# A change to a kernel

A Trainium2 kernel in Tile for eight cores. Each change is traced through the code before it is run; then its result is given, and at the end why.

## The inputs

From the reference program:

~~~python
kernel_name = 'mk_prb_d1_jaxref_r8_6d6c79'
~~~

The reference program's inputs, by name, type and shape, before any split over the cores:

~~~text
L0_attn_x: bfloat16 [4, 1024, 128]
L0_attn_in_proj_w: bfloat16 [256, 128]
L0_attn_in_proj_b: bfloat16 [256]
L0_attn_conv_w: bfloat16 [128, 1, 4]
L0_attn_conv_b: bfloat16 [128]
L0_attn_x_proj_w: bfloat16 [96, 128]
L0_attn_x_proj_b: bfloat16 [96]
L0_attn_dt_proj_w: bfloat16 [128, 64]
L0_attn_dt_proj_b: bfloat16 [128]
L0_attn_A_log: bfloat16 [1, 16]
L0_attn_D_param: bfloat16 [128]
L0_attn_out_proj_w: bfloat16 [128, 128]
L0_attn_out_proj_b: bfloat16 [128]
L0_attn_skip_proj_w: bfloat16 [128, 128]
L0_attn_skip_proj_b: bfloat16 [128]
L0_ffn_rms_w: bfloat16 [128]
L0_ffn_gate_w: bfloat16 [8, 128]
L0_ffn_W1: bfloat16 [8, 128, 512]
L0_ffn_b1: bfloat16 [8, 512]
L0_ffn_W2: bfloat16 [8, 512, 128]
L0_ffn_b2: bfloat16 [8, 128]
~~~

## The kernel

This version passes the check below.

~~~python
import numpy as np
import ml_dtypes
import concourse.bass as bass
from concourse import mybir
from concourse.libnrt import CoreAddress, logical_to_physical_core_id, get_dma_mask_from_physical
F32 = mybir.dt.float32
BF = mybir.dt.bfloat16
U32 = mybir.dt.uint32
I32 = mybir.dt.int32
AF = mybir.ActivationFunctionType
ALU = mybir.AluOpType
AX = mybir.AxisListType
ENG = mybir.EngineType
def input_shard_spec():
    return {
        "L0_attn_x": (("core_a", "core_b"), None, None),
        "L0_attn_A_log": (None, "hbm"),
    }
def kernel(tc, ins, outs):
    nc = tc.nc
    V, S, G, T, Y = nc.vector, nc.scalar, nc.gpsimd, nc.tensor, nc.sync
    out = outs[0]
    x = ins["L0_attn_x"]
    NS = 8
    PAD = 3
    NB = 15
    KS = (slice(0, 4), slice(4, 6), slice(6, 8))
    TS = ((0, 512), (512, 256), (768, 256))
    idn = np.eye(128, dtype=np.float32)
    def table(name, a):
        return nc.inline_tensor(np.ascontiguousarray(a).astype(ml_dtypes.bfloat16), name=name)
    sel = np.zeros((128, 2, 16), np.float32)
    for jj in range(2):
        for n in range(8):
            sel[64 + 8 * jj + n, jj, n] = 1.0
            sel[80 + 8 * jj + n, jj, 8 + n] = 1.0
    cmn = np.zeros((128, 4), np.float32)
    for t in range(3):
        for k in range(3 - t):
            cmn[k, t] = 1.0
    half01 = np.zeros((128, 128), np.float32)
    half01[0:2, :] = 0.5
    rep = lambda v: np.tile(np.asarray(v, np.float32)[None, :], (128, 1))
    tabA = table("tabA", np.concatenate([idn, sel.reshape(128, 32), cmn], axis=1))
    tabB = table("tabB", np.concatenate([np.triu(np.ones((128, 128)), 1), np.ones((128, 128)), rep(8 - np.arange(8)), rep(64 * np.arange(8)), rep(np.arange(16)), 0.5 * idn, half01, idn, 0 * idn, idn], axis=1))
    with (
        tc.sbuf_pool(name="cst", bufs=1) as cst,
        tc.sbuf_pool(name="big", bufs=1) as big,
        tc.sbuf_pool(name="wk", bufs=2) as wk,
        tc.psum_pool(name="pm", bufs=3) as pm,
        tc.psum_pool(name="ph", bufs=2) as ph,
        tc.psum_pool(name="pacc", bufs=1) as pacc,
        tc.manual_schedule(),
    ):
        xa = big.tile([128, 8, 128], BF, name="xa")
        w_in = cst.tile([128, 2, 128], BF, name="w_in")
        tA = cst.tile([128, 164], BF, name="tA")
        cw = cst.tile([128, 4], BF, name="cw")
        vec = cst.tile([128, 6], BF, name="vec")
        wx = cst.tile([96, 129], BF, name="wx")
        w_dt = cst.tile([128, 64], BF, name="w_dt")
        alog = cst.tile([128, NS], BF, name="alog")
        gw = cst.tile([8, 128], BF, name="gw")
        rmsb = cst.tile([8, 128], BF, name="rmsb")
        tB = cst.tile([128, 928], BF, name="tB")
        w_os = cst.tile([128, 2, 128], BF, name="w_os")
        brow = cst.tile([128, 128], BF, name="brow")
        b1p = cst.tile([128, 512], BF, name="b1p")
        b2p = cst.tile([128, 128], BF, name="b2p")
        W1 = big.tile([128, 8, 512], BF, name="W1")
        W2 = big.tile([128, 8, 512], BF, name="W2")
        col = lambda a: a.rearrange("(p o) -> p o", o=1)
        row = lambda a: a.rearrange("(o p) -> o p", o=1)
        Y.dma_start(out=xa[:, 0:4, :], in_=x[0, 0:512, :].rearrange("(p k) d -> p k d", k=4))
        S.dma_start(out=w_in[:], in_=ins["L0_attn_in_proj_w"].rearrange("(a p) d -> p a d", p=128))
        S.dma_start(out=cw[:], in_=ins["L0_attn_conv_w"].rearrange("d a k -> d (a k)"))
        Y.dma_start(out=xa[:, 4:6, :], in_=x[0, 512:768, :].rearrange("(p k) d -> p k d", k=2))
        S.dma_start(out=tA[:], in_=tabA[:, :])
        Y.dma_start(out=xa[:, 6:8, :], in_=x[0, 768:1024, :].rearrange("(p k) d -> p k d", k=2))
        Y.dma_start(out=vec[:, 0:2], in_=ins["L0_attn_in_proj_b"].rearrange("(a p) -> p a", p=128))
        Y.dma_start(out=vec[:, 2:3], in_=col(ins["L0_attn_conv_b"]))
        Y.dma_start(out=wx[:, 0:128], in_=ins["L0_attn_x_proj_w"][:, :])
        Y.dma_start(out=wx[:, 128:129], in_=col(ins["L0_attn_x_proj_b"]))
        Y.dma_start(out=w_dt[:], in_=ins["L0_attn_dt_proj_w"][:, :])
        Y.dma_start(out=vec[:, 3:4], in_=col(ins["L0_attn_dt_proj_b"]))
        Y.dma_start(out=gw[:], in_=ins["L0_ffn_gate_w"][:, :])
        Y.dma_start(out=rmsb[:], in_=ins["L0_ffn_rms_w"][:].partition_broadcast(8))
        Y.dma_start(out=tB[:], in_=tabB[:, :])
        Y.dma_start(out=alog[:], in_=ins["L0_attn_A_log"].rearrange("a n -> (a n)").partition_broadcast(128))
        Y.dma_start(out=vec[:, 4:5], in_=col(ins["L0_attn_D_param"]))
        Y.dma_start(out=vec[:, 5:6], in_=col(ins["L0_ffn_rms_w"]))
        ident = tA[:, 0:128]
        selt = tA[0:96, 128:160].rearrange("p (j n) -> p j n", j=2)
        cm = tA[0:3, 160:163]
        ustr, onesm, rv, m64, i16 = tB[:, 0:128], tB[:, 128:256], tB[:, 256:264], tB[:, 264:272], tB[:, 272:288]
        ihalf, h01 = tB[:, 288:416], tB[:, 416:544]
        t3 = tB[:, 544:928].rearrange("p (a m) -> p a m", a=3)
        S.preload_act_table_set("silu_and_others")
        wz = cst.tile([128, 512], BF, name="wz")
        V.memset(wz[:], 0.0)
        jt = T.partition_id() % 2
        jv = V.partition_id() % 2
        jg = G.partition_id() % 2
        pwarm = pm.tile([128, 512], F32, name="pwarm", tag="m")
        for _ in range(8):
            T.matmul(out=pwarm[:], lhsT=wz[:, 0:128], rhs=wz[:], start=True, stop=True)
        xnT = big.tile([128, PAD + 1024], BF, name="xnT")
        G.memset(xnT[:, 0:PAD], 0.0)
        G.memset(brow[:], 0.0)
        G.memset(b1p[:], 0.0)
        G.memset(b2p[:], 0.0)
        io = cst.tile([128, 64 * NB], F32, name="io")
        G.iota(io[:], pattern=[[1, 64 * NB]], base=0, channel_multiplier=0, allow_small_or_imprecise_dtypes=True)
        pidx = cst.tile([128, 1], F32, name="pidx")
        G.iota(pidx[:], pattern=[[0, 1]], base=0, channel_multiplier=1, allow_small_or_imprecise_dtypes=True)
        mv = cst.tile([128, 8, 2], F32, name="mv")
        rs = cst.tile([128, 8], F32, name="rs")
        nmr = cst.tile([128, 8], F32, name="nmr")
        mhalf = cst.tile([128, 8], F32, name="mhalf")
        G.memset(mhalf[:], -0.5)
        xn = big.tile([128, 8, 128], BF, name="xn")
        cwf = cst.tile([128, 4], F32, name="cwf")
        vecf = cst.tile([128, 6], F32, name="vecf")
        def stats(h):
            st = wk.tile([128, 4, 6], F32, name=f"st{h}", tag="st")
            for q in range(4):
                V.bn_stats(out=st[:, q, :], in_=xa[:, 4 * h + q, :])
            for q in range(4):
                V.bn_aggr(out=mv[:, 4 * h + q, :], in_=st[:, q, :])
            sl = slice(4 * h, 4 * h + 4)
            V.tensor_scalar(out=rs[:, sl], in0=mv[:, sl, 1], scalar1=1e-5, scalar2=None, op0=ALU.add)
            G.tensor_tensor(out=rs[:, sl], in0=rs[:, sl], in1=mhalf[:, 0:4], op=ALU.pow)
        def normalize(h, acts):
            sl = slice(4 * h, 4 * h + 4)
            V.scalar_tensor_tensor(out=nmr[:, sl], in0=mv[:, sl, 0], scalar=-1.0, in1=rs[:, sl], op0=ALU.mult, op1=ALU.mult)
            pt = pm.tile([128, 4, 128], BF, name=f"pt{h}", tag="m")
            for q in range(4):
                i = 4 * h + q
                if q in acts:
                    S.activation(out=xn[:, i, :], in_=xa[:, i, :], func=AF.Identity, scale=rs[:, i:i + 1], bias=nmr[:, i:i + 1])
                else:
                    V.tensor_scalar(out=xn[:, i, :], in0=xa[:, i, :], scalar1=mv[:, i, 0:1], scalar2=rs[:, i:i + 1], op0=ALU.subtract, op1=ALU.mult)
            for q in range(4):
                T.transpose(out=pt[:, q, :], in_=xn[:, 4 * h + q, :], identity=ident)
            return pt
        wk4 = cst.tile([128, 4, 128], BF, name="wk4")
        wT = cst.tile([128, 5, 128], BF, name="wT")
        V.tensor_copy(out=cwf[:], in_=cw[:])
        for k in range(4):
            S.activation(out=wk4[:, k, :], in_=w_in[:, 0, :], func=AF.Copy, scale=cwf[:, k:k + 1])
        pw = pm.tile([128, 6, 128], BF, name="pw", tag="m")
        for k in range(4):
            T.transpose(out=pw[:, k, :], in_=wk4[:, k, :], identity=ident)
        T.transpose(out=pw[:, 4, :], in_=w_in[:, 1, :], identity=ident)
        stats(0)
        stats(1)
        V.tensor_copy(out=vecf[:, 0:3], in_=vec[:, 0:3])
        nbw = cst.tile([128, 3], BF, name="nbw")
        V.tensor_scalar(out=nbw[:], in0=cwf[:, 0:3], scalar1=vecf[:, 0:1], scalar2=-1.0, op0=ALU.mult, op1=ALU.mult)
        pt0 = normalize(0, (3,))
        cs = cst.tile([128, 1], F32, name="cs")
        V.reduce_sum(out=cs[:], in_=cwf[:], axis=AX.X)
        T.transpose(out=pw[0:3, 5, :], in_=nbw[:, :], identity=ident)
        S.copy(out=wT[:], in_=pw[:, 0:5, :])
        bconv = cst.tile([128, 1], F32, name="bconv")
        V.scalar_tensor_tensor(out=bconv[:], in0=cs[:], scalar=vecf[:, 0:1], in1=vecf[:, 2:3], op0=ALU.mult, op1=ALU.add)
        xo = xnT[:, PAD:PAD + 512].rearrange("d (p k) -> d k p", k=4)
        V.tensor_copy(out=xo[:, 0:2, :], in_=pt0[:, 0:2, :])
        S.copy(out=xo[:, 2:4, :], in_=pt0[:, 2:4, :])
        nbT = cst.tile([3, 128], BF, name="nbT")
        V.tensor_copy(out=nbT[:], in_=pw[0:3, 5, :])
        xc = big.tile([128, 1024], BF, name="xc")
        sres = big.tile([128, 1024], BF, name="sres")
        dl = big.tile([128, 1024], F32, name="dl")
        u = big.tile([128, 1024], BF, name="u")
        def conv(h):
            b = PAD + 512 * h
            z = pm.tile([128, 512], F32, name=f"z{h}", tag="m")
            for k in range(4):
                T.matmul(out=z[:], lhsT=wT[:, k, :], rhs=xnT[:, b - 3 + k:b + 509 + k], start=(k == 0), stop=(k == 3 and h == 1))
            if h == 0:
                T.matmul(out=z[:, 0:3], lhsT=nbT[:], rhs=cm, start=False, stop=True)
            S.activation(out=xc[:, 512 * h:512 * h + 512], in_=z[:], func=AF.Silu, bias=bconv[:, 0:1])
        def resid(h):
            b = PAD + 512 * h
            prs = pm.tile([128, 512], F32, name=f"prs{h}", tag="m")
            T.matmul(out=prs[:], lhsT=wT[:, 4, :], rhs=xnT[:, b:b + 512], start=True, stop=True)
            S.activation(out=sres[:, 512 * h:512 * h + 512], in_=prs[:], func=AF.Silu, bias=vecf[:, 1:2])
        pq = ph.tile([128, 512], F32, name="pq", tag="hp")
        pqb = ph.tile([128, 1024], BF, name="pqb", tag="hp")
        wbT = cst.tile([128, 16], BF, name="wbT")
        bbc = cst.tile([16, 1], F32, name="bbc")
        wdT = cst.tile([64, 128], BF, name="wdT")
        wcT = cst.tile([128, 128], BF, name="wcT")
        bdt = cst.tile([128, 1], F32, name="bdt")
        sj = selt[:, bass.ds(jt, 1), :].rearrange("p o n -> p (o n)")
        T.transpose(out=pqb[0:64, 0:128], in_=w_dt[:, :], identity=ident)
        T.matmul(out=pq[:, 0:16], lhsT=wx[:, 0:128], rhs=sj, start=True, stop=True)
        T.matmul(out=pq[0:16, 16:17], lhsT=sj, rhs=wx[:, 128:129], start=True, stop=True)
        V.tensor_copy(out=wdT[:], in_=pqb[0:64, 0:128])
        V.tensor_copy(out=wbT[:], in_=pq[:, 0:16])
        V.tensor_copy(out=bbc[:], in_=pq[0:16, 16:17])
        pt1 = normalize(1, (3,))
        conv(0)
        T.matmul(out=pq[:, 32:160], lhsT=wx[0:64, 0:128], rhs=wdT[:], start=True, stop=True)
        T.matmul(out=pq[:, 160:161], lhsT=wdT[:], rhs=wx[0:64, 128:129], start=True, stop=True)
        for c in (1, 2):
            t0, L = TS[c]
            V.tensor_copy(out=xnT[:, PAD + t0:PAD + t0 + L].rearrange("d (p k) -> d k p", k=2), in_=pt1[:, 2 * c - 2:2 * c, :])
        gf = cst.tile([8, 128], F32, name="gf")
        gm = cst.tile([8, 1], F32, name="gm")
        ghl = cst.tile([8, 2, 128], BF, name="ghl")
        V.tensor_tensor(out=gf[:], in0=gw[:], in1=rmsb[:], op=ALU.mult)
        V.tensor_copy(out=vecf[:, 3:6], in_=vec[:, 3:6])
        V.reduce_sum(out=gm[:], in_=gf[:], axis=AX.X)
        V.tensor_copy(out=wcT[:], in_=pq[:, 32:160])
        V.tensor_scalar(out=gm[:], in0=gm[:], scalar1=1.0 / 128, scalar2=None, op0=ALU.mult)
        V.tensor_tensor(out=bdt[:], in0=pq[:, 160:161], in1=vecf[:, 3:4], op=ALU.add)
        V.tensor_scalar(out=gf[:], in0=gf[:], scalar1=gm[:, 0:1], scalar2=None, op0=ALU.subtract)
        bcd = nc.dram_tensor("bcd", [2, 16, 512], BF)
        bcs = big.tile([128, 16, 1024], BF, name="bcs")
        bcv = [cst.tile([16, 512], BF, name=f"bcv{h}") for h in range(2)]
        def rows(h):
            pb = pm.tile([16, 512], F32, name=f"pb{h}", tag="m")
            T.matmul(out=pb[:], lhsT=wbT[:], rhs=xc[:, 512 * h:512 * h + 512], start=True, stop=True)
            V.tensor_scalar(out=bcv[h][:], in0=pb[:], scalar1=bbc[:, 0:1], scalar2=None, op0=ALU.add)
            Y.dma_start(out=bcd[h, :, :], in_=bcv[h][:])
            for n0 in (0, 8, 4, 12):
                Y.dma_start(out=bcs[:, n0:n0 + 4, 512 * h:512 * h + 512], in_=bcd[h, n0:n0 + 4, :].partition_broadcast(128))
        ptx = pm.tile([128, 5, 128], BF, name="ptx", tag="m")
        for k in range(4):
            T.transpose(out=ptx[:, k, :], in_=xa[:, bass.ds(4 * jt + k, 1), :].rearrange("p o d -> p (o d)"), identity=ident)
        V.tensor_copy(out=ghl[:, 0, :], in_=gf[:])
        V.tensor_tensor(out=ghl[:, 1, :], in0=gf[:], in1=ghl[:, 0, :], op=ALU.subtract)
        resid(0)
        conv(1)
        for h in range(2):
            Y.dma_start(out=W1[:, 4 * h:4 * h + 4, :], in_=ins["L0_ffn_W1"][4 * h:4 * h + 4, :, :].rearrange("e d f -> d e f"))
        for i in range(2):
            T.transpose(out=ptx[:, 4, 8 * i:8 * i + 8], in_=ghl[:, i, :], identity=ident[0:8, 0:8])
        rows(0)
        xrT = big.tile([128, 4, 128], BF, name="xrT")
        V.tensor_copy(out=xrT[:], in_=ptx[:, 0:4, :])
        gT = cst.tile([128, 16], BF, name="gT")
        V.tensor_copy(out=gT[:], in_=ptx[:, 4, 0:16])
        resid(1)
        rows(1)
        def softplus(h):
            pdt = pm.tile([128, 512], F32, name=f"pdt{h}", tag="m")
            T.matmul(out=pdt[:], lhsT=wcT[:], rhs=xc[:, 512 * h:512 * h + 512], start=True, stop=True)
            S.activation(out=dl[:, 512 * h:512 * h + 512], in_=pdt[:], func=AF.Softplus, bias=bdt[:, 0:1])
        softplus(0)
        softplus(1)
        for h in range(2):
            Y.dma_start(out=W2[:, 4 * h:4 * h + 4, :], in_=ins["L0_ffn_W2"][4 * h:4 * h + 4, :, :].rearrange("e (p a) d -> p e (a d)", a=4))
        Y.dma_start(out=b1p[0:8, :], in_=ins["L0_ffn_b1"][:, :])
        Y.dma_start(out=b2p[0:8, :], in_=ins["L0_ffn_b2"][:, :])
        Y.dma_start(out=w_os[:, 0, :], in_=ins["L0_attn_out_proj_w"][:, :])
        Y.dma_start(out=w_os[:, 1, :], in_=ins["L0_attn_skip_proj_w"][:, :])
        Y.dma_start(out=brow[0:1, :], in_=row(ins["L0_attn_out_proj_b"]))
        Y.dma_start(out=brow[1:2, :], in_=row(ins["L0_attn_skip_proj_b"]))
        aneg = cst.tile([128, NS], F32, name="aneg")
        S.activation(out=aneg[:], in_=alog[:], func=AF.Exp)
        G.tensor_scalar(out=aneg[:], in0=aneg[:], scalar1=-1.0, scalar2=None, op0=ALU.mult)
        a = big.tile([128, NS, 1024], F32, name="a")
        def decay(n, h):
            sl = slice(512 * h, 512 * h + 512)
            S.activation(out=a[:, n, sl], in_=dl[:, sl], func=AF.Exp, scale=aneg[:, n:n + 1])
        ms = cst.tile([128, 8], F32, name="ms")
        G.tensor_tensor(out=ms[:], in0=rs[:], in1=rs[:], op=ALU.mult)
        G.tensor_tensor(out=ms[:], in0=ms[:], in1=mv[:, :, 1], op=ALU.mult)
        r2 = cst.tile([128, 8], F32, name="r2")
        G.tensor_scalar(out=r2[:], in0=ms[:], scalar1=1e-6, scalar2=None, op0=ALU.add)
        G.tensor_tensor(out=r2[:], in0=r2[:], in1=mhalf[:], op=ALU.pow)
        own = bass.ds(4 * jg, 4)
        rf = cst.tile([128, 4], F32, name="rf")
        G.tensor_tensor(out=rf[:], in0=rs[:, own], in1=r2[:, own], op=ALU.mult)
        xnr = big.tile([128, 4, 128], BF, name="xnr")
        G.tensor_tensor(out=xnr[:], in0=xn[:, own, :], in1=r2[:, own].unsqueeze(2).broadcast_to([128, 4, 128]), op=ALU.mult)
        pg = pm.tile([128, 4, 8], F32, name="pg", tag="m")
        for k in range(4):
            for i in range(2):
                T.matmul(out=pg[:, k, :], lhsT=xrT[:, k, :], rhs=gT[:, 8 * i:8 * i + 8], start=(i == 0), stop=(i == 1))
        lg = cst.tile([128, 4, 8], F32, name="lg")
        V.tensor_copy(out=lg[:], in_=pg[:])
        mx = cst.tile([128, 4], F32, name="mx")
        V.reduce_max(out=mx[:], in_=lg[:], axis=AX.X)
        b8 = lambda t: t[:].unsqueeze(2).broadcast_to([128, 4, 8])
        oh = cst.tile([128, 4, 8], F32, name="oh")
        rvb = rv.unsqueeze(1).broadcast_to([128, 4, 8])
        V.tensor_tensor(out=oh[:], in0=lg[:], in1=b8(mx), op=ALU.is_equal)
        V.tensor_tensor(out=lg[:], in0=lg[:], in1=b8(mx), op=ALU.subtract)
        V.tensor_tensor(out=oh[:], in0=oh[:], in1=rvb, op=ALU.mult)
        G.tensor_tensor(out=lg[:], in0=lg[:], in1=b8(rf), op=ALU.mult)
        m2 = cst.tile([128, 4], F32, name="m2")
        V.reduce_max(out=m2[:], in_=oh[:], axis=AX.X)
        ohb = cst.tile([128, 4, 8], BF, name="ohb")
        V.tensor_tensor(out=ohb[:], in0=rvb, in1=b8(m2), op=ALU.is_equal)
        pr = pm.tile([128, 5, 8], F32, name="pr", tag="m")
        T.matmul(out=pr[:], lhsT=wz[:, 0:128], rhs=wz[:, 0:40], start=True, stop=False)
        T.matmul(out=pr[:, 0:4, :], lhsT=ustr, rhs=ohb[:], start=False, stop=False)
        for g in range(4):
            T.matmul(out=pr[:, g + 1:5, :], lhsT=onesm, rhs=ohb[:, g:g + 1, :].broadcast_to([128, 4 - g, 8]), start=False, stop=(g == 3))
        V.tensor_tensor(out=u[:, 0:512], in0=dl[:, 0:512], in1=xc[:, 0:512], op=ALU.mult)
        nbm = cst.tile([128, 8, 8], F32, name="nbm")
        V.tensor_tensor(out=nbm[:], in0=pr[:, 4, :].unsqueeze(2).broadcast_to([128, 8, 8]), in1=m64.unsqueeze(1).broadcast_to([128, 8, 8]), op=ALU.is_gt)
        nb = cst.tile([128, 8], F32, name="nb")
        V.reduce_sum(out=nb[:], in_=nbm[:], axis=AX.X)
        ci = cst.tile([128, 8], F32, name="ci")
        V.tensor_tensor_scan(out=ci[:], data0=onesm[:, 0:8], data1=nb[:], initial=0.0, op0=ALU.mult, op1=ALU.add)
        bex = cst.tile([128, 8], F32, name="bex")
        V.tensor_tensor(out=bex[:], in0=ci[:], in1=nb[:], op=ALU.subtract)
        cmp = cst.tile([128, 16, 8], F32, name="cmp")
        V.tensor_tensor(out=cmp[:], in0=i16.unsqueeze(2).broadcast_to([128, 16, 8]), in1=ci[:].unsqueeze(1).broadcast_to([128, 16, 8]), op=ALU.is_ge)
        ps = cst.tile([128, 4, 8], F32, name="ps")
        V.scalar_tensor_tensor(out=ps[:], in0=bex[:].unsqueeze(1).broadcast_to([128, 4, 8]), scalar=64.0, in1=pr[:, 0:4, :], op0=ALU.mult, op1=ALU.add)
        eb = cst.tile([128, 16], F32, name="eb")
        V.reduce_sum(out=eb[:], in_=cmp[:], axis=AX.X)
        V.tensor_tensor(out=ps[:], in0=ps[:], in1=ohb[:], op=ALU.mult)
        ebi = cst.tile([128, 16], I32, name="ebi")
        V.tensor_scalar(out=ebi[:], in0=eb[:], scalar1=7.0, scalar2=None, op0=ALU.min)
        pos = cst.tile([128, 4], F32, name="pos")
        V.reduce_sum(out=pos[:], in_=ps[:], axis=AX.X)
        ohs = cst.tile([128, 16], BF, name="ohs")
        V.tensor_scalar(out=ohs[:], in0=eb[:], scalar1=7.0, scalar2=pidx[:, 0:1], op0=ALU.min, op1=ALU.is_equal)
        posi = cst.tile([128, 4], I32, name="posi")
        G.tensor_copy(out=posi[:], in_=pos[:])
        P = big.tile([128, 4, 64 * NB], BF, name="P")
        for g in range(4):
            V.tensor_scalar(out=P[:, g, :], in0=io[:], scalar1=pos[:, g:g + 1], scalar2=None, op0=ALU.is_equal)
        V.tensor_tensor(out=u[:, 512:1024], in0=dl[:, 512:1024], in1=xc[:, 512:1024], op=ALU.mult)
        for n in range(4):
            decay(n, 0)
        S.activation(out=lg[:], in_=lg[:], func=AF.Exp)
        HB = ((0, 8), (8, 7))
        xg = big.tile([128, 64 * NB], BF, name="xg")
        for b0, nbk in HB:
            sl = slice(64 * b0, 64 * (b0 + nbk))
            pxg = ph.tile([128, 64 * nbk], F32, name=f"pxg{b0}", tag="hp")
            for g in range(4):
                T.matmul(out=pxg[:], lhsT=xnr[:, g, :], rhs=P[:, g, sl], start=(g == 0), stop=(g == 3))
            S.activation(out=xg[:, sl], in_=pxg[:], func=AF.Copy, scale=vecf[:, 5:6])
        for n in range(4, 8):
            decay(n, 0)
        for n in range(8):
            decay(n, 1)
        _, ev = nc.values_load_multi_w_load_instructions(ebi[0:1, 0:NB], engines=[ENG.PE], min_val=0, max_val=7, skip_runtime_bounds_check_because="clamped to 7 by the min above")
        W1v = W1[:].rearrange("d e (p a) -> d e a p", a=4)
        b1v = b1p[:].rearrange("e (p a) -> e a p", a=4)
        hsb = big.tile([128, 4, 64 * NB], BF, name="hsb")
        ysb = big.tile([64, 16, 128], BF, name="ysb")
        y2d = nc.dram_tensor("y2d", [64 * NB, 128], BF)
        def up(hf, q):
            b0, nbk = HB[hf]
            hp = ph.tile([128, 64 * nbk], F32, name="hp", tag="hp")
            T.matmul(out=hp[:], lhsT=b1v[:, q, :], rhs=ohs[:, b0:b0 + nbk].unsqueeze(2).broadcast_to([128, nbk, 64]), start=True, stop=False)
            for b in range(nbk):
                T.matmul(out=hp[:, 64 * b:64 * b + 64], lhsT=W1v[:, bass.ds(ev[b0 + b], 1), q, :].rearrange("d o p -> d (o p)"), rhs=xg[:, 64 * (b0 + b):64 * (b0 + b + 1)], start=False, stop=(b == nbk - 1))
            S.activation(out=hsb[:, q, 64 * b0:64 * (b0 + nbk)], in_=hp[:], func=AF.Silu)
        y2s = {}
        def down(b):
            i, k = b // 4, b % 4
            if k == 0:
                y2s[i] = pacc.tile([64, 4, 128], F32, name=f"y2{i}", tag=f"y2{i % 2}")
            o = y2s[i][:, k, :]
            T.matmul(out=o, lhsT=ohs[:, b:b + 1].broadcast_to([128, 64]), rhs=b2p[:], start=True, stop=False)
            for q in range(4):
                T.matmul(out=o, lhsT=hsb[:, q, 64 * b:64 * b + 64], rhs=W2[:, bass.ds(ev[b], 1), 128 * q:128 * q + 128].rearrange("f o d -> f (o d)"), start=False, stop=(q == 3))
            if k == 3 or b == NB - 1:
                S.copy(out=ysb[:, 4 * i:4 * i + k + 1, :], in_=y2s[i][:, 0:k + 1, :])
                Y.dma_start(out=y2d[256 * i:256 * i + 64 * (k + 1), :].rearrange("(g p) d -> p g d", p=64), in_=ysb[:, 4 * i:4 * i + k + 1, :])
        ffn_units = [lambda q=q: up(0, q) for q in range(4)]
        for q in range(4):
            ffn_units += [lambda q=q: up(1, q), lambda q=q: down(2 * q), lambda q=q: down(2 * q + 1)]
        ffn_units += [lambda b=b: down(b) for b in range(8, NB)]
        dbu = big.tile([128, NS, 1024], BF, name="dbu")
        hst = big.tile([128, NS, 1024], BF, name="hst")
        diagD = cst.tile([128, 128], BF, name="diagD")
        got = big.tile([128, 8, 1024], BF, name="got")
        send = big.tile([128, 8, 128], BF, name="send")
        groups = [(0, 0, 2), (0, 2, 4), (0, 4, 6), (0, 6, 8), (1, 0, 4), (1, 4, 8), (2, 0, 4), (2, 4, 6), (2, 6, 8)]
        def pre(c, n0, n1, e):
            t0, L = TS[c]
            sl = slice(t0, t0 + L)
            ub = u[:, sl].unsqueeze(1).broadcast_to([128, n1 - n0, L])
            e.tensor_tensor(out=dbu[:, n0:n1, sl], in0=bcs[:, n0:n1, sl], in1=ub, op=ALU.mult)
        def scan(c, n0, n1, yp):
            t0, L = TS[c]
            for n in range(n0, n1):
                init = 0.0 if c == 0 else hst[:, n, t0 - 1:t0]
                V.tensor_tensor_scan(out=hst[:, n, t0:t0 + L], data0=a[:, n, t0:t0 + L], data1=dbu[:, n, t0:t0 + L], initial=init, op0=ALU.mult, op1=ALU.add)
            yc = wk.tile([128, n1 - n0, L], BF, name="yc", tag="yc", bufs=3)
            V.tensor_tensor(out=yc[:], in0=hst[:, n0:n1, t0:t0 + L], in1=bcs[:, 8 + n0:8 + n1, t0:t0 + L], op=ALU.mult)
            for n in range(n0, n1):
                T.matmul(out=yp[:], lhsT=ident, rhs=yc[:, n - n0, :], start=False, stop=(n == NS - 1))
        def y0(c):
            t0, L = TS[c]
            yp = pacc.tile([128, L], F32, name=f"yp{c}", tag="yp")
            T.matmul(out=yp[:], lhsT=diagD[:], rhs=xc[:, t0:t0 + L], start=True, stop=False)
            return yp
        def gated(c, yp):
            t0, L = TS[c]
            yg = cst.tile([128, L], BF, name=f"yg{c}")
            V.tensor_tensor(out=yg[:], in0=yp[:], in1=sres[:, t0:t0 + L], op=ALU.mult)
            return yg
        G.tensor_scalar(out=diagD[:], in0=ihalf, scalar1=vecf[:, 4:5], scalar2=None, op0=ALU.mult)
        pw2 = pm.tile([128, 2, 128], BF, name="pw2", tag="m")
        wT2 = cst.tile([128, 2, 128], BF, name="wT2")
        pool_pre = {(0, 4), (0, 6), (1, 0), (1, 4), (2, 0)}
        pre(*groups[0], V)
        pre(*groups[1], V)
        G.memset(got[:, :, 0:512].bitcast(U32), 0)
        for g in groups:
            if g[0:2] in pool_pre:
                pre(*g, G)
        G.memset(got[:, :, 512:1024].bitcast(U32), 0)
        yps, ygs = {}, {}
        for s, (c, n0, n1) in enumerate(groups):
            if s + 2 < len(groups) and groups[s + 2][0:2] not in pool_pre:
                pre(*groups[s + 2], V)
            if n0 == 0:
                if c:
                    ygs[c - 1] = gated(c - 1, yps[c - 1])
                yps[c] = y0(c)
            scan(c, n0, n1, yps[c])
            if s == 1:
                for i in range(2):
                    T.transpose(out=pw2[:, i, :], in_=w_os[:, i, :], identity=ident)
                V.tensor_copy(out=wT2[:, 0, :], in_=pw2[:, 0, :])
                V.tensor_scalar(out=wT2[:, 1, :], in0=pw2[:, 1, :], scalar1=0.5, scalar2=None, op0=ALU.mult)
            if s >= 2:
                for _ in range(3):
                    if ffn_units:
                        ffn_units.pop(0)()
        for f in ffn_units:
            f()
        sm = cst.tile([128, 4], F32, name="sm")
        V.reduce_sum(out=sm[:], in_=lg[:], axis=AX.X)
        V.reciprocal(out=sm[:], in_=sm[:])
        ffg = big.tile([128, 4, 128], BF, name="ffg")
        ffm = big.tile([128, 4, 128], BF, name="ffm")
        for g in range(4):
            G.indirect_dma_start(out=ffg[:, g, :], out_offset=None, in_=y2d[:, :], in_offset=bass.IndirectOffsetOnAxis(ap=posi[:, g:g + 1], axis=0))
        G.tensor_tensor(out=ffm[:], in0=ffg[:], in1=sm[:].unsqueeze(2).broadcast_to([128, 4, 128]), op=ALU.mult)
        ygs[2] = gated(2, yps[2])
        for c in range(3):
            t0, L = TS[c]
            sl = KS[c]
            K = sl.stop - sl.start
            xk = xnT[:, PAD + t0:PAD + t0 + L].rearrange("d (p k) -> d k p", k=K)
            yk = ygs[c][:].rearrange("d (p k) -> d k p", k=K)
            po = pm.tile([128, K, 128], F32, name="po", tag="m")
            T.matmul(out=po[:], lhsT=ihalf, rhs=xa[:, sl, :], start=True, stop=False)
            T.matmul(out=po[:], lhsT=h01, rhs=brow[:].unsqueeze(1).broadcast_to([128, K, 128]), start=False, stop=False)
            mc = t3[:, bass.ds(jt + (1 if c else 0), 1), :].rearrange("p o m -> p (o m)")
            for k in range(K):
                T.matmul(out=po[:, k, :], lhsT=xk[:, k, :], rhs=wT2[:, 1, :], start=False, stop=False)
            for k in range(K):
                T.matmul(out=po[:, k, :], lhsT=yk[:, k, :], rhs=wT2[:, 0, :], start=False, stop=False)
            g0 = sl.start % 4
            T.matmul(out=po[:], lhsT=mc, rhs=ffm[:, g0:g0 + K, :], start=False, stop=True)
            V.tensor_copy(out=send[:, sl, :], in_=po[:])
        with tc.collective(replica_groups=[list(range(8))], shared_outs=[got[:]], sems=3) as cc:
            for c in range(3):
                gs = slice(128 * KS[c].start, 128 * KS[c].stop)
                for arm in tc.SwitchCoreId([ENG.Pool], n=128):
                    r = arm.logical % 8
                    if r != 0:
                        tgt = logical_to_physical_core_id(arm.logical - r, 0)
                        ca = CoreAddress.from_physical(tgt)
                        mask = get_dma_mask_from_physical(arm.pa.phys, tgt)
                        cc.remote_dma(got[:, r, gs], send[:, KS[c], :].rearrange("p k d -> p (k d)"), remote_sem=cc.sems[c], pid=ca.pnc, routing_id=ca.rid, dma_engine_mask=mask)
                    else:
                        cc.wait_entry_barrier(synchronizes=[got[:, :, gs]])
                        cc.wait_inc(cc.sems[c], 3 * 16 + 4 * 8, acquire=[got[:, :, gs]])
        for c in range(3):
            sl = KS[c]
            K = sl.stop - sl.start
            gs = slice(128 * sl.start, 128 * sl.stop)
            fin = cst.tile([128, 4, K * 128], BF, name=f"fin{c}")
            V.tensor_tensor(out=fin[:, 0, :], in0=send[:, sl, :].rearrange("p k d -> p (k d)"), in1=got[:, 1, gs], op=ALU.add)
            gv = got[:, :, gs].rearrange("p (b h) t -> p b h t", h=2)
            V.tensor_tensor(out=fin[:, 1:4, :], in0=gv[:, 1:4, 0, :], in1=gv[:, 1:4, 1, :], op=ALU.add)
            t0 = TS[c][0]
            Y.dma_start(out=out[:, t0:t0 + 128 * K, :].rearrange("b (p k) d -> p b (k d)", k=K), in_=fin[:])
~~~

## The check

Each version is built for the chip and then run in the instruction-level simulator with its race detector on. The run must end, and the outputs must be finite and agree with the reference within bounds. A version can fail by a data race, a semaphore race, a deadlock, NaN or inf, wrong values, a read of memory that it has not written, or a refusal by the build. The simulator fills memory that was never written with NaN and refuses most reads of bytes that still belong to an earlier tile. Tile gives a tile its slot at its first write; tiles of one tag take their slots in the order in which the code first writes them, while other ready work may be reordered; a deadlock over slots is found when the kernel is built.

## Change 1, to the kernel above

~~~diff
--- before.py
+++ after.py
@@ -47,9 +47,9 @@
         tc.sbuf_pool(name="cst", bufs=1) as cst,
         tc.sbuf_pool(name="big", bufs=1) as big,
         tc.sbuf_pool(name="wk", bufs=2) as wk,
-        tc.psum_pool(name="pm", bufs=3) as pm,
+        tc.psum_pool(name="pm", bufs=4) as pm,
         tc.psum_pool(name="ph", bufs=2) as ph,
-        tc.psum_pool(name="pacc", bufs=1) as pacc,
+        tc.psum_pool(name="pacc", bufs=2) as pacc,
         tc.manual_schedule(),
     ):
         xa = big.tile([128, 8, 128], BF, name="xa")
@@ -73,22 +73,26 @@
         row = lambda a: a.rearrange("(o p) -> o p", o=1)
         Y.dma_start(out=xa[:, 0:4, :], in_=x[0, 0:512, :].rearrange("(p k) d -> p k d", k=4))
         S.dma_start(out=w_in[:], in_=ins["L0_attn_in_proj_w"].rearrange("(a p) d -> p a d", p=128))
+        S.dma_start(out=tA[:], in_=tabA[:, :])
         S.dma_start(out=cw[:], in_=ins["L0_attn_conv_w"].rearrange("d a k -> d (a k)"))
         Y.dma_start(out=xa[:, 4:6, :], in_=x[0, 512:768, :].rearrange("(p k) d -> p k d", k=2))
-        S.dma_start(out=tA[:], in_=tabA[:, :])
         Y.dma_start(out=xa[:, 6:8, :], in_=x[0, 768:1024, :].rearrange("(p k) d -> p k d", k=2))
         Y.dma_start(out=vec[:, 0:2], in_=ins["L0_attn_in_proj_b"].rearrange("(a p) -> p a", p=128))
         Y.dma_start(out=vec[:, 2:3], in_=col(ins["L0_attn_conv_b"]))
+        Y.dma_start(out=gw[:], in_=ins["L0_ffn_gate_w"][:, :])
+        Y.dma_start(out=rmsb[:], in_=ins["L0_ffn_rms_w"][:].partition_broadcast(8))
         Y.dma_start(out=wx[:, 0:128], in_=ins["L0_attn_x_proj_w"][:, :])
         Y.dma_start(out=wx[:, 128:129], in_=col(ins["L0_attn_x_proj_b"]))
         Y.dma_start(out=w_dt[:], in_=ins["L0_attn_dt_proj_w"][:, :])
         Y.dma_start(out=vec[:, 3:4], in_=col(ins["L0_attn_dt_proj_b"]))
-        Y.dma_start(out=gw[:], in_=ins["L0_ffn_gate_w"][:, :])
-        Y.dma_start(out=rmsb[:], in_=ins["L0_ffn_rms_w"][:].partition_broadcast(8))
+        Y.dma_start(out=vec[:, 4:5], in_=col(ins["L0_attn_D_param"]))
+        Y.dma_start(out=vec[:, 5:6], in_=col(ins["L0_ffn_rms_w"]))
         Y.dma_start(out=tB[:], in_=tabB[:, :])
         Y.dma_start(out=alog[:], in_=ins["L0_attn_A_log"].rearrange("a n -> (a n)").partition_broadcast(128))
-        Y.dma_start(out=vec[:, 4:5], in_=col(ins["L0_attn_D_param"]))
-        Y.dma_start(out=vec[:, 5:6], in_=col(ins["L0_ffn_rms_w"]))
+        Y.dma_start(out=w_os[:, 0, :], in_=ins["L0_attn_out_proj_w"][:, :])
+        Y.dma_start(out=w_os[:, 1, :], in_=ins["L0_attn_skip_proj_w"][:, :])
+        Y.dma_start(out=brow[0:1, :], in_=row(ins["L0_attn_out_proj_b"]))
+        Y.dma_start(out=brow[1:2, :], in_=row(ins["L0_attn_skip_proj_b"]))
         ident = tA[:, 0:128]
         selt = tA[0:96, 128:160].rearrange("p (j n) -> p j n", j=2)
         cm = tA[0:3, 160:163]
@@ -145,34 +149,16 @@
             return pt
         wk4 = cst.tile([128, 4, 128], BF, name="wk4")
         wT = cst.tile([128, 5, 128], BF, name="wT")
-        V.tensor_copy(out=cwf[:], in_=cw[:])
-        for k in range(4):
-            S.activation(out=wk4[:, k, :], in_=w_in[:, 0, :], func=AF.Copy, scale=cwf[:, k:k + 1])
-        pw = pm.tile([128, 6, 128], BF, name="pw", tag="m")
-        for k in range(4):
-            T.transpose(out=pw[:, k, :], in_=wk4[:, k, :], identity=ident)
-        T.transpose(out=pw[:, 4, :], in_=w_in[:, 1, :], identity=ident)
-        stats(0)
-        stats(1)
-        V.tensor_copy(out=vecf[:, 0:3], in_=vec[:, 0:3])
-        nbw = cst.tile([128, 3], BF, name="nbw")
-        V.tensor_scalar(out=nbw[:], in0=cwf[:, 0:3], scalar1=vecf[:, 0:1], scalar2=-1.0, op0=ALU.mult, op1=ALU.mult)
-        pt0 = normalize(0, (3,))
-        cs = cst.tile([128, 1], F32, name="cs")
-        V.reduce_sum(out=cs[:], in_=cwf[:], axis=AX.X)
-        T.transpose(out=pw[0:3, 5, :], in_=nbw[:, :], identity=ident)
-        S.copy(out=wT[:], in_=pw[:, 0:5, :])
-        bconv = cst.tile([128, 1], F32, name="bconv")
-        V.scalar_tensor_tensor(out=bconv[:], in0=cs[:], scalar=vecf[:, 0:1], in1=vecf[:, 2:3], op0=ALU.mult, op1=ALU.add)
-        xo = xnT[:, PAD:PAD + 512].rearrange("d (p k) -> d k p", k=4)
-        V.tensor_copy(out=xo[:, 0:2, :], in_=pt0[:, 0:2, :])
-        S.copy(out=xo[:, 2:4, :], in_=pt0[:, 2:4, :])
-        nbT = cst.tile([3, 128], BF, name="nbT")
-        V.tensor_copy(out=nbT[:], in_=pw[0:3, 5, :])
+        xrT = big.tile([128, 4, 128], BF, name="xrT")
         xc = big.tile([128, 1024], BF, name="xc")
         sres = big.tile([128, 1024], BF, name="sres")
         dl = big.tile([128, 1024], F32, name="dl")
         u = big.tile([128, 1024], BF, name="u")
+        pt = {}
+        def warm(n):
+            w = pm.tile([128, 512], F32, name="warm", tag="m")
+            for _ in range(n):
+                T.matmul(out=w[:], lhsT=wz[:, 0:128], rhs=wz[:], start=True, stop=True)
         def conv(h):
             b = PAD + 512 * h
             z = pm.tile([128, 512], F32, name=f"z{h}", tag="m")
@@ -186,6 +172,50 @@
             prs = pm.tile([128, 512], F32, name=f"prs{h}", tag="m")
             T.matmul(out=prs[:], lhsT=wT[:, 4, :], rhs=xnT[:, b:b + 512], start=True, stop=True)
             S.activation(out=sres[:, 512 * h:512 * h + 512], in_=prs[:], func=AF.Silu, bias=vecf[:, 1:2])
+        bcd = nc.dram_tensor("bcd", [2, 16, 512], BF)
+        bcs = big.tile([128, 16, 1024], BF, name="bcs")
+        bcv = [cst.tile([16, 512], BF, name=f"bcv{h}") for h in range(2)]
+        def rows(h):
+            pb = pm.tile([16, 512], F32, name=f"pb{h}", tag="m")
+            T.matmul(out=pb[:], lhsT=wbT[:], rhs=xc[:, 512 * h:512 * h + 512], start=True, stop=True)
+            V.tensor_scalar(out=bcv[h][:], in0=pb[:], scalar1=bbc[:, 0:1], scalar2=None, op0=ALU.add)
+            Y.dma_start(out=bcd[h, :, :], in_=bcv[h][:])
+            for n0 in (0, 8, 4, 12):
+                Y.dma_start(out=bcs[:, n0:n0 + 4, 512 * h:512 * h + 512], in_=bcd[h, n0:n0 + 4, :].partition_broadcast(128))
+        def softplus(h):
+            pdt = pm.tile([128, 512], F32, name=f"pdt{h}", tag="m")
+            T.matmul(out=pdt[:], lhsT=wcT[:], rhs=xc[:, 512 * h:512 * h + 512], start=True, stop=True)
+            S.activation(out=dl[:, 512 * h:512 * h + 512], in_=pdt[:], func=AF.Softplus, bias=bdt[:, 0:1])
+        ptx = pm.tile([128, 5, 128], BF, name="ptx", tag="m")
+        for k in range(4):
+            T.transpose(out=ptx[:, k, :], in_=xa[:, bass.ds(4 * jt + k, 1), :].rearrange("p o d -> p (o d)"), identity=ident)
+        stats(0)
+        V.tensor_copy(out=cwf[:], in_=cw[:])
+        for k in range(4):
+            S.activation(out=wk4[:, k, :], in_=w_in[:, 0, :], func=AF.Copy, scale=cwf[:, k:k + 1])
+        pw = pm.tile([128, 6, 128], BF, name="pw", tag="m")
+        T.transpose(out=pw[:, 4, :], in_=w_in[:, 1, :], identity=ident)
+        for k in range(4):
+            T.transpose(out=pw[:, k, :], in_=wk4[:, k, :], identity=ident)
+        stats(1)
+        pt[0] = normalize(0, (3,))
+        S.copy(out=wT[:], in_=pw[:, 0:5, :])
+        V.tensor_copy(out=vecf[:, 0:3], in_=vec[:, 0:3])
+        cs = cst.tile([128, 1], F32, name="cs")
+        V.reduce_sum(out=cs[:], in_=cwf[:], axis=AX.X)
+        nbw = cst.tile([128, 3], BF, name="nbw")
+        V.tensor_scalar(out=nbw[:], in0=cwf[:, 0:3], scalar1=vecf[:, 0:1], scalar2=-1.0, op0=ALU.mult, op1=ALU.mult)
+        bconv = cst.tile([128, 1], F32, name="bconv")
+        V.scalar_tensor_tensor(out=bconv[:], in0=cs[:], scalar=vecf[:, 0:1], in1=vecf[:, 2:3], op0=ALU.mult, op1=ALU.add)
+        T.transpose(out=pw[0:3, 5, :], in_=nbw[:, :], identity=ident)
+        xo = xnT[:, PAD:PAD + 512].rearrange("d (p k) -> d k p", k=4)
+        V.tensor_copy(out=xo[:, 0:2, :], in_=pt[0][:, 0:2, :])
+        S.copy(out=xo[:, 2:4, :], in_=pt[0][:, 2:4, :])
+        nbT = cst.tile([3, 128], BF, name="nbT")
+        V.tensor_copy(out=nbT[:], in_=pw[0:3, 5, :])
+        warm(2)
+        conv(0)
+        pt[1] = normalize(1, (3,))
         pq = ph.tile([128, 512], F32, name="pq", tag="hp")
         pqb = ph.tile([128, 1024], BF, name="pqb", tag="hp")
         wbT = cst.tile([128, 16], BF, name="wbT")
@@ -200,68 +230,41 @@
         V.tensor_copy(out=wdT[:], in_=pqb[0:64, 0:128])
         V.tensor_copy(out=wbT[:], in_=pq[:, 0:16])
         V.tensor_copy(out=bbc[:], in_=pq[0:16, 16:17])
-        pt1 = normalize(1, (3,))
-        conv(0)
         T.matmul(out=pq[:, 32:160], lhsT=wx[0:64, 0:128], rhs=wdT[:], start=True, stop=True)
         T.matmul(out=pq[:, 160:161], lhsT=wdT[:], rhs=wx[0:64, 128:129], start=True, stop=True)
-        for c in (1, 2):
-            t0, L = TS[c]
-            V.tensor_copy(out=xnT[:, PAD + t0:PAD + t0 + L].rearrange("d (p k) -> d k p", k=2), in_=pt1[:, 2 * c - 2:2 * c, :])
+        for c, e in ((1, V.tensor_copy), (2, S.copy)):
+            t0, L = TS[c]
+            e(out=xnT[:, PAD + t0:PAD + t0 + L].rearrange("d (p k) -> d k p", k=2), in_=pt[1][:, 2 * c - 2:2 * c, :])
+        V.tensor_copy(out=vecf[:, 3:6], in_=vec[:, 3:6])
+        V.tensor_copy(out=wcT[:], in_=pq[:, 32:160])
+        V.tensor_tensor(out=bdt[:], in0=pq[:, 160:161], in1=vecf[:, 3:4], op=ALU.add)
+        rows(0)
+        for h in range(2):
+            Y.dma_start(out=W1[:, 4 * h:4 * h + 4, :], in_=ins["L0_ffn_W1"][4 * h:4 * h + 4, :, :].rearrange("e d f -> d e f"))
+        conv(1)
         gf = cst.tile([8, 128], F32, name="gf")
         gm = cst.tile([8, 1], F32, name="gm")
         ghl = cst.tile([8, 2, 128], BF, name="ghl")
         V.tensor_tensor(out=gf[:], in0=gw[:], in1=rmsb[:], op=ALU.mult)
-        V.tensor_copy(out=vecf[:, 3:6], in_=vec[:, 3:6])
         V.reduce_sum(out=gm[:], in_=gf[:], axis=AX.X)
-        V.tensor_copy(out=wcT[:], in_=pq[:, 32:160])
         V.tensor_scalar(out=gm[:], in0=gm[:], scalar1=1.0 / 128, scalar2=None, op0=ALU.mult)
-        V.tensor_tensor(out=bdt[:], in0=pq[:, 160:161], in1=vecf[:, 3:4], op=ALU.add)
         V.tensor_scalar(out=gf[:], in0=gf[:], scalar1=gm[:, 0:1], scalar2=None, op0=ALU.subtract)
-        bcd = nc.dram_tensor("bcd", [2, 16, 512], BF)
-        bcs = big.tile([128, 16, 1024], BF, name="bcs")
-        bcv = [cst.tile([16, 512], BF, name=f"bcv{h}") for h in range(2)]
-        def rows(h):
-            pb = pm.tile([16, 512], F32, name=f"pb{h}", tag="m")
-            T.matmul(out=pb[:], lhsT=wbT[:], rhs=xc[:, 512 * h:512 * h + 512], start=True, stop=True)
-            V.tensor_scalar(out=bcv[h][:], in0=pb[:], scalar1=bbc[:, 0:1], scalar2=None, op0=ALU.add)
-            Y.dma_start(out=bcd[h, :, :], in_=bcv[h][:])
-            for n0 in (0, 8, 4, 12):
-                Y.dma_start(out=bcs[:, n0:n0 + 4, 512 * h:512 * h + 512], in_=bcd[h, n0:n0 + 4, :].partition_broadcast(128))
-        ptx = pm.tile([128, 5, 128], BF, name="ptx", tag="m")
-        for k in range(4):
-            T.transpose(out=ptx[:, k, :], in_=xa[:, bass.ds(4 * jt + k, 1), :].rearrange("p o d -> p (o d)"), identity=ident)
         V.tensor_copy(out=ghl[:, 0, :], in_=gf[:])
+        V.tensor_copy(out=xrT[:], in_=ptx[:, 0:4, :])
         V.tensor_tensor(out=ghl[:, 1, :], in0=gf[:], in1=ghl[:, 0, :], op=ALU.subtract)
-        resid(0)
-        conv(1)
-        for h in range(2):
-            Y.dma_start(out=W1[:, 4 * h:4 * h + 4, :], in_=ins["L0_ffn_W1"][4 * h:4 * h + 4, :, :].rearrange("e d f -> d e f"))
         for i in range(2):
             T.transpose(out=ptx[:, 4, 8 * i:8 * i + 8], in_=ghl[:, i, :], identity=ident[0:8, 0:8])
-        rows(0)
-        xrT = big.tile([128, 4, 128], BF, name="xrT")
-        V.tensor_copy(out=xrT[:], in_=ptx[:, 0:4, :])
         gT = cst.tile([128, 16], BF, name="gT")
         V.tensor_copy(out=gT[:], in_=ptx[:, 4, 0:16])
-        resid(1)
-        rows(1)
-        def softplus(h):
-            pdt = pm.tile([128, 512], F32, name=f"pdt{h}", tag="m")
-            T.matmul(out=pdt[:], lhsT=wcT[:], rhs=xc[:, 512 * h:512 * h + 512], start=True, stop=True)
-            S.activation(out=dl[:, 512 * h:512 * h + 512], in_=pdt[:], func=AF.Softplus, bias=bdt[:, 0:1])
+        resid(0)
+        pg = ph.tile([128, 4, 8], F32, name="pg", tag="hp")
+        for k in range(4):
+            for i in range(2):
+                T.matmul(out=pg[:, k, :], lhsT=xrT[:, k, :], rhs=gT[:, 8 * i:8 * i + 8], start=(i == 0), stop=(i == 1))
         softplus(0)
         softplus(1)
-        for h in range(2):
-            Y.dma_start(out=W2[:, 4 * h:4 * h + 4, :], in_=ins["L0_ffn_W2"][4 * h:4 * h + 4, :, :].rearrange("e (p a) d -> p e (a d)", a=4))
-        Y.dma_start(out=b1p[0:8, :], in_=ins["L0_ffn_b1"][:, :])
-        Y.dma_start(out=b2p[0:8, :], in_=ins["L0_ffn_b2"][:, :])
-        Y.dma_start(out=w_os[:, 0, :], in_=ins["L0_attn_out_proj_w"][:, :])
-        Y.dma_start(out=w_os[:, 1, :], in_=ins["L0_attn_skip_proj_w"][:, :])
-        Y.dma_start(out=brow[0:1, :], in_=row(ins["L0_attn_out_proj_b"]))
-        Y.dma_start(out=brow[1:2, :], in_=row(ins["L0_attn_skip_proj_b"]))
         aneg = cst.tile([128, NS], F32, name="aneg")
         S.activation(out=aneg[:], in_=alog[:], func=AF.Exp)
-        G.tensor_scalar(out=aneg[:], in0=aneg[:], scalar1=-1.0, scalar2=None, op0=ALU.mult)
         a = big.tile([128, NS, 1024], F32, name="a")
         def decay(n, h):
             sl = slice(512 * h, 512 * h + 512)
@@ -277,10 +280,11 @@
         G.tensor_tensor(out=rf[:], in0=rs[:, own], in1=r2[:, own], op=ALU.mult)
         xnr = big.tile([128, 4, 128], BF, name="xnr")
         G.tensor_tensor(out=xnr[:], in0=xn[:, own, :], in1=r2[:, own].unsqueeze(2).broadcast_to([128, 4, 128]), op=ALU.mult)
-        pg = pm.tile([128, 4, 8], F32, name="pg", tag="m")
-        for k in range(4):
-            for i in range(2):
-                T.matmul(out=pg[:, k, :], lhsT=xrT[:, k, :], rhs=gT[:, 8 * i:8 * i + 8], start=(i == 0), stop=(i == 1))
+        diagD = cst.tile([128, 128], BF, name="diagD")
+        G.tensor_scalar(out=diagD[:], in0=ihalf, scalar1=vecf[:, 4:5], scalar2=None, op0=ALU.mult)
+        got = big.tile([128, 8, 1024], BF, name="got")
+        G.memset(got[:, :, 0:512].bitcast(U32), 0)
+        G.tensor_scalar(out=aneg[:], in0=aneg[:], scalar1=-1.0, scalar2=None, op0=ALU.mult)
         lg = cst.tile([128, 4, 8], F32, name="lg")
         V.tensor_copy(out=lg[:], in_=pg[:])
         mx = cst.tile([128, 4], F32, name="mx")
@@ -291,17 +295,21 @@
         V.tensor_tensor(out=oh[:], in0=lg[:], in1=b8(mx), op=ALU.is_equal)
         V.tensor_tensor(out=lg[:], in0=lg[:], in1=b8(mx), op=ALU.subtract)
         V.tensor_tensor(out=oh[:], in0=oh[:], in1=rvb, op=ALU.mult)
-        G.tensor_tensor(out=lg[:], in0=lg[:], in1=b8(rf), op=ALU.mult)
+        V.tensor_tensor(out=lg[:], in0=lg[:], in1=b8(rf), op=ALU.mult)
         m2 = cst.tile([128, 4], F32, name="m2")
         V.reduce_max(out=m2[:], in_=oh[:], axis=AX.X)
         ohb = cst.tile([128, 4, 8], BF, name="ohb")
         V.tensor_tensor(out=ohb[:], in0=rvb, in1=b8(m2), op=ALU.is_equal)
-        pr = pm.tile([128, 5, 8], F32, name="pr", tag="m")
+        pr = ph.tile([128, 5, 8], F32, name="pr", tag="hp")
         T.matmul(out=pr[:], lhsT=wz[:, 0:128], rhs=wz[:, 0:40], start=True, stop=False)
         T.matmul(out=pr[:, 0:4, :], lhsT=ustr, rhs=ohb[:], start=False, stop=False)
         for g in range(4):
             T.matmul(out=pr[:, g + 1:5, :], lhsT=onesm, rhs=ohb[:, g:g + 1, :].broadcast_to([128, 4 - g, 8]), start=False, stop=(g == 3))
-        V.tensor_tensor(out=u[:, 0:512], in0=dl[:, 0:512], in1=xc[:, 0:512], op=ALU.mult)
+        rows(1)
+        for h in range(2):
+            Y.dma_start(out=W2[:, 4 * h:4 * h + 4, :], in_=ins["L0_ffn_W2"][4 * h:4 * h + 4, :, :].rearrange("e (p a) d -> p e (a d)", a=4))
+        Y.dma_start(out=b1p[0:8, :], in_=ins["L0_ffn_b1"][:, :])
+        Y.dma_start(out=b2p[0:8, :], in_=ins["L0_ffn_b2"][:, :])
         nbm = cst.tile([128, 8, 8], F32, name="nbm")
         V.tensor_tensor(out=nbm[:], in0=pr[:, 4, :].unsqueeze(2).broadcast_to([128, 8, 8]), in1=m64.unsqueeze(1).broadcast_to([128, 8, 8]), op=ALU.is_gt)
         nb = cst.tile([128, 8], F32, name="nb")
@@ -325,13 +333,14 @@
         V.tensor_scalar(out=ohs[:], in0=eb[:], scalar1=7.0, scalar2=pidx[:, 0:1], op0=ALU.min, op1=ALU.is_equal)
         posi = cst.tile([128, 4], I32, name="posi")
         G.tensor_copy(out=posi[:], in_=pos[:])
+        V.tensor_tensor(out=u[:, 0:512], in0=dl[:, 0:512], in1=xc[:, 0:512], op=ALU.mult)
         P = big.tile([128, 4, 64 * NB], BF, name="P")
         for g in range(4):
             V.tensor_scalar(out=P[:, g, :], in0=io[:], scalar1=pos[:, g:g + 1], scalar2=None, op0=ALU.is_equal)
         V.tensor_tensor(out=u[:, 512:1024], in0=dl[:, 512:1024], in1=xc[:, 512:1024], op=ALU.mult)
-        for n in range(4):
+        S.activation(out=lg[:], in_=lg[:], func=AF.Exp)
+        for n in range(6):
             decay(n, 0)
-        S.activation(out=lg[:], in_=lg[:], func=AF.Exp)
         HB = ((0, 8), (8, 7))
         xg = big.tile([128, 64 * NB], BF, name="xg")
         for b0, nbk in HB:
@@ -340,10 +349,9 @@
             for g in range(4):
                 T.matmul(out=pxg[:], lhsT=xnr[:, g, :], rhs=P[:, g, sl], start=(g == 0), stop=(g == 3))
             S.activation(out=xg[:, sl], in_=pxg[:], func=AF.Copy, scale=vecf[:, 5:6])
-        for n in range(4, 8):
+        for n in range(6, 8):
             decay(n, 0)
-        for n in range(8):
-            decay(n, 1)
+        resid(1)
         _, ev = nc.values_load_multi_w_load_instructions(ebi[0:1, 0:NB], engines=[ENG.PE], min_val=0, max_val=7, skip_runtime_bounds_check_because="clamped to 7 by the min above")
         W1v = W1[:].rearrange("d e (p a) -> d e a p", a=4)
         b1v = b1p[:].rearrange("e (p a) -> e a p", a=4)
@@ -361,7 +369,7 @@
         def down(b):
             i, k = b // 4, b % 4
             if k == 0:
-                y2s[i] = pacc.tile([64, 4, 128], F32, name=f"y2{i}", tag=f"y2{i % 2}")
+                y2s[i] = pm.tile([64, 4, 128], F32, name=f"y2{i}", tag="m")
             o = y2s[i][:, k, :]
             T.matmul(out=o, lhsT=ohs[:, b:b + 1].broadcast_to([128, 64]), rhs=b2p[:], start=True, stop=False)
             for q in range(4):
@@ -375,8 +383,6 @@
         ffn_units += [lambda b=b: down(b) for b in range(8, NB)]
         dbu = big.tile([128, NS, 1024], BF, name="dbu")
         hst = big.tile([128, NS, 1024], BF, name="hst")
-        diagD = cst.tile([128, 128], BF, name="diagD")
-        got = big.tile([128, 8, 1024], BF, name="got")
         send = big.tile([128, 8, 128], BF, name="send")
         groups = [(0, 0, 2), (0, 2, 4), (0, 4, 6), (0, 6, 8), (1, 0, 4), (1, 4, 8), (2, 0, 4), (2, 4, 6), (2, 6, 8)]
         def pre(c, n0, n1, e):
@@ -403,37 +409,34 @@
             yg = cst.tile([128, L], BF, name=f"yg{c}")
             V.tensor_tensor(out=yg[:], in0=yp[:], in1=sres[:, t0:t0 + L], op=ALU.mult)
             return yg
-        G.tensor_scalar(out=diagD[:], in0=ihalf, scalar1=vecf[:, 4:5], scalar2=None, op0=ALU.mult)
-        pw2 = pm.tile([128, 2, 128], BF, name="pw2", tag="m")
-        wT2 = cst.tile([128, 2, 128], BF, name="wT2")
         pool_pre = {(0, 4), (0, 6), (1, 0), (1, 4), (2, 0)}
         pre(*groups[0], V)
         pre(*groups[1], V)
-        G.memset(got[:, :, 0:512].bitcast(U32), 0)
         for g in groups:
             if g[0:2] in pool_pre:
                 pre(*g, G)
         G.memset(got[:, :, 512:1024].bitcast(U32), 0)
+        pw2 = pm.tile([128, 2, 128], BF, name="pw2", tag="m")
+        for i in range(2):
+            T.transpose(out=pw2[:, i, :], in_=w_os[:, i, :], identity=ident)
+        wT2 = cst.tile([128, 2, 128], BF, name="wT2")
+        S.copy(out=wT2[:, 0, :], in_=pw2[:, 0, :])
+        S.mul(out=wT2[:, 1, :], in_=pw2[:, 1, :], mul=0.5)
         yps, ygs = {}, {}
+        quota = {0: 2, 1: 4, 2: 5, 3: 6, 4: 6}
         for s, (c, n0, n1) in enumerate(groups):
             if s + 2 < len(groups) and groups[s + 2][0:2] not in pool_pre:
                 pre(*groups[s + 2], V)
             if n0 == 0:
-                if c:
-                    ygs[c - 1] = gated(c - 1, yps[c - 1])
                 yps[c] = y0(c)
             scan(c, n0, n1, yps[c])
-            if s == 1:
-                for i in range(2):
-                    T.transpose(out=pw2[:, i, :], in_=w_os[:, i, :], identity=ident)
-                V.tensor_copy(out=wT2[:, 0, :], in_=pw2[:, 0, :])
-                V.tensor_scalar(out=wT2[:, 1, :], in0=pw2[:, 1, :], scalar1=0.5, scalar2=None, op0=ALU.mult)
-            if s >= 2:
-                for _ in range(3):
-                    if ffn_units:
-                        ffn_units.pop(0)()
-        for f in ffn_units:
-            f()
+            if n0 == 0 and c:
+                ygs[c - 1] = gated(c - 1, yps[c - 1])
+            for _ in range(quota.get(s, 0)):
+                if ffn_units:
+                    ffn_units.pop(0)()
+        for n in range(8):
+            decay(n, 1)
         sm = cst.tile([128, 4], F32, name="sm")
         V.reduce_sum(out=sm[:], in_=lg[:], axis=AX.X)
         V.reciprocal(out=sm[:], in_=sm[:])
~~~

### Trace

1. Hunks in order.
 - Pools: `pm` 3 to 4, `pacc` 1 to 2.
 - DMA list: `tA`, `gw`, `rmsb`, `vec[:, 4:6]`, `w_os` and both `brow` rows move earlier.
 - Prologue: reordered; `ptx` is first written before `pw`, and `warm(2)` is new on tag "m".
 - `rows` and `softplus` are defined earlier; `rows(0)`, `conv(1)` and the gate path are reordered; `pg` goes to tag "hp".
 - Pool queue: `diagD` and the first memset of `got` come earlier, the `aneg` negation later.
 - Router: the `lg` multiply goes to V, `pr` to tag "hp", and `rows(1)` with the W2 and b1/b2 DMAs comes after `pr`.
 - Decay: six, then two, of `decay(n, 0)`; `resid(1)` stands where `decay(n, 1)` stood.
 - `y2` tiles go from `pacc` to tag "m".
 - Scan loop: `wT2` copies go to ACT, `gated` runs after `scan`, a quota replaces three units per step, and `decay(n, 1)` runs after the loop.

2. PSUM space. `pm` has one tag with 4 banks, `ph` one tag with 2, and `pacc` now only `yp` with 2, since `y2` left it. That is 8 banks of 2 KiB, the eight that the Trainium skill's PSUM page gives. `y2` is 4 x 128 x 4 = 2048 bytes, one bank. It fits.

3. Does the long-lived `ptx` block tag "m"? First writes run `pwarm`, `ptx`, `pw`, `pt0`, then `warm`, `z0`, `pt1`. `ptx` lives until `V.tensor_copy(out=gT[:], in_=ptx[:, 4, 0:16])`. Slots come from a free pool, so `warm` can take `pwarm`'s bank after its matmuls. `z0` can take that of `warm`, `pw` or `pt0`; the last two end with the `nbT` and `xo` copies, which precede `conv(0)` and need nothing from it. After that three banks serve `pt1`, `pb0`, `z1`, `prs0` and `pdt0`, each with one short evacuation. No cycle is found.

4. Tag "hp": `pq`, `pqb`, `pg`, `pr`, `pxg0`, `pxg8`, `hp`. `pqb` ends at the `wdT` copy and `pq` at the `bdt` add, both before `pg`. `pr` takes the other bank; `pg` ends at the `lg` copy, and `pr`'s last reader is the `ps` operation, ahead of `P`, which `pxg` needs. This closes.

5. Moved names. `rows(0)` needs `wbT`, `bbc` and `xc` first half, all written above the call. `softplus` needs `wcT` and `bdt`, both copied before. `diagD` uses `ihalf` and `vecf[:, 4:5]`, written by `V.tensor_copy(out=vecf[:, 3:6], ...)` earlier. `S.mul` from PSUM into SBUF is legal for ACT. The Pool engine touches no PSUM in the moved lines.

6. Are the earlier DMAs still ordered after the memsets? `Y.dma_start(out=brow[0:1, :], ...)` and the one for `brow[1:2, :]` now stand in the opening DMA list. `G.memset(brow[:], 0.0)` comes later in the code, after `pwarm`. The WAW dependency follows code order, so the memset waits for the DMAs and then zeroes rows 0 and 1. The matmul with `h01` and `brow` then adds zero: half the sum of the out and skip projection biases is lost on every core. Nothing writes `brow` again. That is a wrong value wherever these biases are not zero; the drawn inputs are not printed. `b1p` and `b2p` keep their DMAs after their memsets.

7. Quota. Units number 4 + 12 + 7 = 23. The quota is 2 + 4 + 5 + 6 + 6 = 23, so the list is empty after s = 4 and dropping the trailing `for f in ffn_units` loses no unit. `down(14)` is the last, at s = 4. `yp` has two banks: `yp2` at s = 6 needs the bank of `yp0`, released by `gated(0)` at s = 4. This closes.

8. Who writes `a` before each scan? Writers are only `decay(n, h)`, with `out=a[:, n, sl]` and `sl = slice(512 * h, 512 * h + 512)`. Before the loop, `range(6)` and `range(6, 8)` give all eight n for h = 0, columns 0 to 511. The h = 1 calls now stand after the loop.
 - s = 0, group (0, 0, 2): `data0=a[:, 0, 0:512]`, written.
 - s = 3, group (0, 6, 8): `a[:, 6:8, 0:512]`, written.
 - s = 4, group (1, 0, 4): t0 = 512, L = 256, so `data0=a[:, 0, 512:768]`. No instruction has written these bytes.
 - s = 8, group (2, 6, 8): `a[:, 7, 768:1024]`, also unwritten.

9. Could scheduling save it? The read precedes the write in code, so the dependency between `scan` and `decay(n, 1)` is write after read: ACT's write is held until V's scan has read. `tc.manual_schedule()` and tracking by access history give no edge the other way. `a` is in pool `big` with bufs=1 and its own tag, so no earlier contents are meant to be there. The scan at s = 4 reads memory never written, which the simulator fills with NaN.

10. Remaining places. `resid(1)` writes `sres[:, 512:1024]` before `gated(1)` reads it. `u` second half is written before `pre` for c = 1, and `rows(1)` fills `bcs` second half before the pool `pre` of (1, 0). `sm` reads `lg` after ACT's Exp, as its code order demands.

11. Weighing. Two faults stand: the zeroed `brow`, felt only in the final values, and the scans of c = 1 and c = 2 reading `a` columns 512 to 1023 before any write. The second is certain on every schedule and comes first, at the first scan of s = 4. NaN is its consequence, so the forecast is a read of unwritten memory, with NaN as the nearest alternative label.

Verdict before the run: it reads memory that it has not written, or goes out of bounds (chance of passing: 2 in 100).

### Result

The version read memory that it had not written, or went out of bounds.

~~~text
concourse.bass_interp.WorkerFailure: Worker process crashed during simulation: 1 (exit code 1), 2 (exit code 1), 3 (exit code 1), 4 (exit code 1), 5 (exit code 1), 6 (exit code 1), 7 (exit code 1), 8 (exit code 1)
Worker 1 raised RuntimeError: Attempt to read data for sbuf tensor a_349 (id: 60) accessed memory that's uninitialized
(The other workers' errors are in this exception's `raised`, and on stderr.)
~~~

## Trying a fix

Steps 8 and 9 already found this fault: `a_349` in worker 1's message is likely tile `a`, read by a group with t0 = 512 or later. All `decay(n, 1)` must precede the loop. Step 6's `brow` needs its memset ahead of both DMAs, which keeps them early.

~~~diff
--- before.py
+++ after.py
@@ -92,4 +92,5 @@
         Y.dma_start(out=w_os[:, 0, :], in_=ins["L0_attn_out_proj_w"][:, :])
         Y.dma_start(out=w_os[:, 1, :], in_=ins["L0_attn_skip_proj_w"][:, :])
+        G.memset(brow[:], 0.0)
         Y.dma_start(out=brow[0:1, :], in_=row(ins["L0_attn_out_proj_b"]))
         Y.dma_start(out=brow[1:2, :], in_=row(ins["L0_attn_skip_proj_b"]))
@@ -111,5 +112,4 @@
         xnT = big.tile([128, PAD + 1024], BF, name="xnT")
         G.memset(xnT[:, 0:PAD], 0.0)
-        G.memset(brow[:], 0.0)
         G.memset(b1p[:], 0.0)
         G.memset(b2p[:], 0.0)
@@ -353,4 +353,6 @@
             decay(n, 0)
         resid(1)
+        for n in range(8):
+            decay(n, 1)
         _, ev = nc.values_load_multi_w_load_instructions(ebi[0:1, 0:NB], engines=[ENG.PE], min_val=0, max_val=7, skip_runtime_bounds_check_because="clamped to 7 by the min above")
         W1v = W1[:].rearrange("d e (p a) -> d e a p", a=4)
@@ -436,6 +438,4 @@
                 if ffn_units:
                     ffn_units.pop(0)()
-        for n in range(8):
-            decay(n, 1)
         sm = cst.tile([128, 4], F32, name="sm")
         V.reduce_sum(out=sm[:], in_=lg[:], axis=AX.X)
~~~

All sixteen slices of `a` are now written before the first scan, and the `brow` DMAs land after its memset, so both biases survive. The moved calls touch no PSUM and add no tile: the eight banks stay as counted. The SP queue now waits for one Pool memset that waits for nothing, so no cycle arises. What remains is a hidden fault in the many reordered prologue lines, which seems unlikely. Chance of passing: 89 in 100.

The patched version passed the check.

The run confirms that the patched version passes the check; it was not run on a chip. The patch cures the fault, but "must precede the loop" is too strict: `decay(n, 1)` for n below 4 is first needed by group (1, 0, 4), the rest by (1, 4, 8). It gives up the late second-half decays. The end of trip s = 3 would also serve. No run tested the `brow` hunks alone.

## Why change 1 failed

The rule, from the check's own terms, is that for most reads, the scan's here among them, the bytes must be written by code that comes before their first read; where the read comes first, tracking only holds the write back behind it. The `scan` lines also stand in the first passing kernel; there `decay(n, 1)` for all eight n came before the loop, and that order protected them.

A chip would be harmed too: the code has the scans of c = 1 and c = 2 take whatever SBUF held there as decay factors. The chip was not run.

The trace in hindsight. Step 8 decided it, by listing the columns `decay` had written against t0 = 512 at s = 4; step 9 rightly excluded scheduling as a rescue. Two side remarks in step 3 are false. One is "each with one short evacuation": `pt[1]` has two, `V.tensor_copy` for c = 1 and `S.copy` for c = 2. The other is that three banks serve `prs0` and `pdt0`: the `gT` copy, the last use of `ptx`, comes before `resid(0)`, so all four banks serve them. The slot argument still holds. The unit count of 23 and the eight banks recount correctly.

The result settles the order of faults in step 11: the checker stopped at the uninitialized read, before any output was compared. So the failing run did not judge step 6's `brow`, zeroed after its DMAs. The patched version mends both places at once, so its pass does not show whether the lost biases alone would have failed the comparison. No step rested on a left-out line.

To carry over. When a block of writes is moved past a loop, list the columns each loop trip reads and confirm that, in code order, a writer comes before the first read of them. When a DMA moves earlier, check that the memset of its tile still comes before it.
